# A change to a kernel

A Trainium2 kernel in raw Bass. Each change is traced through the code before it is run; then its result is given, and at the end why.

## The inputs

From the reference program:

~~~python
kernel_name = 'mk_flamingo_gated_d2_seqx_r8_1e4a97'
~~~

The reference program's inputs, by name, type and shape:

~~~text
x: float32 [16, 256, 128]
ctx_1024: float32 [16, 64, 128]
mask_BxS2_if1: int32 [16, 64]
mask_BxS2_ik0: int32 [16, 64]
g_xattn: float32 [2]
g_ffn: float32 [2]
L0_xattn_Wq: float32 [128, 128]
L0_xattn_Wk: float32 [128, 128]
L0_xattn_Wv: float32 [128, 128]
L0_xattn_Wo: float32 [128, 128]
L0_ffn_wqkv: float32 [2, 128, 1536]
L0_ffn_q_scale: float32 [2, 64]
L0_ffn_k_scale: float32 [2, 64]
L0_ffn_wo: float32 [2, 512, 128]
L0_ffn_ln_g: float32 [2, 128]
L0_ffn_ln_b: float32 [2, 128]
L0_ffn_w1: float32 [2, 128, 682]
L0_ffn_b1: float32 [2, 682]
L0_ffn_w2: float32 [2, 341, 128]
L0_ffn_b2: float32 [2, 128]
L1_xattn_Wq: float32 [128, 128]
L1_xattn_bq: float32 [128]
L1_xattn_Wk: float32 [128, 128]
L1_xattn_bk: float32 [128]
L1_xattn_Wv: float32 [128, 128]
L1_xattn_bv: float32 [128]
L1_xattn_Wfc: float32 [128, 128]
L1_xattn_bfc: float32 [128]
L1_ffn_router_w: float32 [8, 128]
L1_ffn_w1: float32 [128, 1536]
L1_ffn_w2: float32 [1536, 128]
~~~

## The kernel

This version passes the check below. Parts that the changes do not touch are left out, as marked.

~~~python
from contextlib import ExitStack
import numpy as np
import concourse.bass as bass
from concourse import mybir
F32 = mybir.dt.float32
F32R = mybir.dt.float32r
BF16 = mybir.dt.bfloat16
I32 = mybir.dt.int32
U32 = mybir.dt.uint32
ALU = mybir.AluOpType
ACT = mybir.ActivationFunctionType
AX_X = mybir.AxisListType.X
P = 128
D = 128
B, S, SC = 16, 256, 64
T = B * S // P
UPS = S // P
XH, XD = 16, 8
XP = XH // 2
HALF = D // 2
LH, LD, WIN = 8, 64, 64
LP = LH // 2
INNER = LH * LD
# ... lines 24 to 26 left out
EW = [128] * 4 + [256] * 4
E = len(EW)
CH = sum(EW) // P
UNROLL = 4
# ... lines 31 to 50 left out
def constants():
# ... lines 52 to 54 left out
    own = (p[:, None] % HALF // XD == np.arange(XH // 2)[None, :]).astype(f)
# ... lines 56 to 79 left out
def after(eng, sem, count):
    if count > 0:
        eng.wait_ge(sem, count)
def settle(eng, totals):
    for sem, count in totals:
        eng.wait_ge(sem, count)
class Shared:
    def __init__(self, nc, a, out, ctx):
        self.nc, self.a, self.out, self.ctx = nc, a, out, ctx
        def sb(name, cols, dt=F32, rows=P):
            return ctx.enter_context(nc.sbuf_tensor(name, [rows, cols], dt))
# ... lines 91 to 94 left out
        self.ident = c32[:, 0:P]
        o, nt = P, UPS * 2 * LD
        self.own, self.own_pad = c32[:, o:o + XH // 2], c32[:, o + XH // 2:o + XH]
# ... lines 98 to 115 left out
        self.kT = [sb(f"kT{l}", 2 * B * SC, F32R) for l in range(2)]
        self.vall = [sb(f"vall{l}", B * D) for l in range(2)]
# ... lines 118 to 125 left out
        self.w1, self.w2, self.rw = sb("w1", CH * P), sb("w2", CH * D), sb("rw", E)
        self.s_aw, self.s_mw, self.s_ew = (ctx.enter_context(nc.semaphore(i)) for i in ("aw", "mw", "ew"))
        self.n_aw, self.n_mw = 16 * 8, 16 * 13
    def sem(self, name):
        return self.ctx.enter_context(self.nc.semaphore(name))
def tok(t, n):
    return t[:, D * n:D * n + D]
# ... lines 133 to 142 left out
class Phase:
# ... lines 144 to 146 left out
    def sb(self, label, cols, dt=F32, rows=P):
        return self.mem.enter_context(self.g.nc.sbuf_tensor(f"{self.name}_{label}", [rows, cols], dt))
    def many(self, label, n, cols, dt=F32):
        return [self.sb(f"{label}{i}", cols, dt) for i in range(n)]
    def bank(self, label, at, n=1):
        with ExitStack() as mem:
            if at:
                mem.enter_context(self.g.nc.psum_tensor(f"{self.name}_{label}_below", [P, 512 * at], F32))
            return mem.enter_context(self.g.nc.psum_tensor(f"{self.name}_{label}", [P, 512 * n], F32))
    def take(self, pe, l, label):
        for sem, count in self.taken[l][label]:
            pe.wait_ge(sem, count)
# ... lines 159 to 181 left out
def load_expert_weights(sp, g):
    a = g.a
    sp.dma_start(g.w1[:, :], a["L1_ffn_w1"]).then_inc(g.s_ew, 16)
    sp.dma_start(g.rw[:, :], a["router_wT"]).then_inc(g.s_ew, 16)
    sp.dma_start(g.w2[:, :].rearrange("p (c d) -> p c d", d=D), a["L1_ffn_w2"].rearrange("(c p) d -> p c d", p=P))\
        .then_inc(g.s_ew, 16)
class Norm:
    def __init__(self, g, name):
        self.g = g
        self.s_st, self.s_rs, self.s_nm = (g.sem(f"{name}_{i}") for i in ("stats", "rstd", "norm"))
    def stats(self, v, k, t, src):
        after(v, self.s_nm, k - 1)
        v.bn_stats(t[:, 0:6], src).then_inc(self.s_st, 1)
        v.wait_ge(self.s_st, 2 * k + 1)
        v.bn_aggr(t[:, 6:8], t[:, 0:6]).then_inc(self.s_st, 1)
    def rstd(self, g, k, t):
        g.wait_ge(self.s_st, 2 * k + 2)
        after(g, self.s_nm, k - 1)
        g.tensor_scalar(t[:, 8:9], t[:, 7:8], 1e-5, None, ALU.add).then_inc(self.s_rs, 1)
        g.wait_ge(self.s_rs, 2 * k + 1)
        g.tensor_tensor(t[:, 9:10], t[:, 8:9], self.g.neg_half, ALU.pow).then_inc(self.s_rs, 1)
    def norm(self, v, k, t, dst, src):
        v.wait_ge(self.s_rs, 2 * k + 2)
        v.tensor_scalar(dst, src, t[:, 6:7], t[:, 9:10], ALU.subtract, ALU.mult).then_inc(self.s_nm, 1)
class Setup(Phase):
    def __init__(self, g):
        super().__init__(g, "c")
        self.s_key, self.s_val, self.s_id, self.s_tri, self.s_row0, self.s_row1, self.s_mc, self.s_g, self.s_val1, self.s_key1, \
            self.s_bq, self.s_rest, self.s_clear, self.s_tanh, self.s_c16, self.s_k, self.s_ks, self.s_kl, self.s_md, \
            self.s_bk, self.s_km, self.s_km0, self.s_mk, self.s_vp, self.s_ve, self.s_vq, self.s_v1, self.s_mr = (g.sem(f"c_{i}") for i in (
                "key", "val", "id", "tri", "row0", "row1", "mc", "g", "val1", "key1", "bq", "rest", "clear", "tanh", "c16", "k",
                "ks", "kl", "md", "bk", "km", "km0", "mk", "vp", "ve", "vq", "v1", "mr"))
        self.s_x = [g.sem(f"c_x{i}") for i in range(3)]
        self.s_wq, self.s_wo = [g.sem(f"c_wq{i}") for i in range(2)], [g.sem(f"c_wo{i}") for i in range(2)]
# ... lines 216 to 234 left out
    def sync(self, sp, l, s):
        g, a = self.g, self.g.a
        if s == -3:
# ... lines 238 to 245 left out
            for i in range(2):
                sp.dma_start(self.maskci[SC * i:SC * i + SC, :], a["mask0T"]).then_inc(self.s_mc, 16)
# ... lines 248 to 263 left out
    def product_k(self, pe, l, i):
        for j in range(2):
            at = slice(512 * j, 512 * j + 512)
# ... lines 267 to 309 left out
    def scalar(self, act, l, s):
# ... lines 311 to 314 left out
        if s in (3, 4):
            for q in (2 * s - 6, 2 * s - 5):
                act.wait_ge(self.s_vq, q + 1)
                act.activation(g.vall[1][:, 512 * q:512 * q + 512], self.ps_v1[q], ACT.Copy).then_inc(self.s_v1, 1)
# ... lines 319 to 325 left out
    def small_parts(self, v, l, i):
# ... lines 327 to 331 left out
        else:
            v.tensor_tensor(low, src, low, ALU.subtract).then_inc(self.s_kl, 1)
    def masked_v(self, v, q):
        g = self.g
        v.wait_ge(self.s_vp, q + 1)
        v.tensor_tensor(g.vall[0][:, 512 * q:512 * q + 512].rearrange("p (b d) -> p b d", d=D),
                        self.ps_v0[q].rearrange("p (b d) -> p b d", d=D),
                        self.maskw[:, 4 * q:4 * q + 4].unsqueeze(2).broadcast_to([P, 4, D]), ALU.mult).then_inc(self.s_ve, 1)
    def vector(self, v, l, s):
        g = self.g
        if s == -3:
# ... lines 343 to 346 left out
            for rows, to, at in ((slice(SC, P), slice(0, B), slice(0, B)), (slice(0, SC), slice(1, B), slice(0, B - 1)),
                                 (slice(0, SC), slice(0, 1), slice(B - 1, B))):
                v.tensor_scalar(self.maskw[rows, to], self.maskci[rows, at], 0.0, None, ALU.not_equal).then_inc(self.s_md, 1)
# ... lines 350 to 364 left out
    def pad_row(self, v, l):
        row = slice(HALF, HALF + 1)
        for i in range(2):
            v.tensor_scalar(self.g.kTm[row, B * SC * i:B * SC * i + B * SC], self.g.mask1[row, :] if l else self.maski[0][row, :], 0.0,
                            -1e10 * XD ** 0.5 if l else PADDED, ALU.is_equal, ALU.mult).then_inc(self.s_mk, 1)
    def gpsimd(self, p, l, s):
# ... lines 371 to 375 left out
        c, wait = divmod(s - 2 * T - 8, 3)
        if 0 <= c < 8 and not wait:
            at, keys = slice(512 * (c % 4), 512 * (c % 4) + 512), slice(512 * (c % 2), 512 * (c % 2) + 512)
# ... lines 379 to 381 left out
            after(p, self.s_km, c)
            if c < 4:
                k = g.kT[1][:, at]
                p.tensor_tensor(k, k, g.mask1[:, keys], ALU.mult).then_inc(self.s_km, 1)
            else:
                p.tensor_copy(g.kTm[0:HALF, at], g.kT[1][0:HALF, at]).then_inc(self.s_km, 1)
        if s == 4:
            p.wait_ge(self.s_rest, 32)
            p.tensor_copy(g.c16[:, :], self.c16f[:, :]).then_inc(self.s_c16, 1)
LAG = 8
class Cross(Phase):
    def __init__(self, g):
# ... lines 394 to 402 stand in the diff
        self.vpair = self.many("vpair", 2, XP * 32)
        self.e, self.eT = self.many("e", 2, XH * SC), self.many("eT", 2, XH * SC)
        self.od = self.many("od", 2, 2 * P)
        self.on, self.onT = self.many("on", 2, D), self.many("onT", 2, D)
        self.st, self.stat = self.many("st", 4, 32), self.many("stat", 2, 2 * XH)
        self.banks = []
        for l, (s, t, x, q, o, w) in enumerate(((0, 2, 4, 5, 6, 7), (4, 2, 6, 7, 0, 1))):
            self.banks.append([self.bank(f"ps_s{l}", s, 2), self.bank(f"ps_t{l}", t, 2), self.bank(f"ps_x{l}", x),
                               self.bank(f"ps_q{l}", q), self.bank(f"ps_o{l}", o), self.bank(f"ps_w{l}", w)])
    def rooted(self, l, n):
        return 3 * ((T + LAG) * l + n + 1)
    def sync(self, sp, l, s):
        if s == 0 and not l:
            for part in range(8):
                load_attention_weights(sp, self.g, 0, part)
            load_mlp_weights(sp, self.g, 0)
    def tensor(self, pe, l, s):
        g = self.g
        ps_s, ps_t, ps_x, ps_q, ps_o, ps_w = self.banks[l]
        n = s - 3
        if 0 <= n < T:
            k, b = T * l + n, n // 2
            pe.wait_ge(self.s_qc, k + 1)
# ... lines 426 to 437 stand in the diff
        n = s - 2
        if 0 <= n < T:
            k = T * l + n
            pe.wait_ge(self.s_hc, k + 1)
            after(pe, self.s_qc, k)
            after(pe, self.s_qr, k)
            if n == 0:
                self.take(pe, l, "q")
                pe.wait_ge(self.setup.s_wq[l], 32)
            for i in range(2):
                m = pe.matmul(ps_q[:, P * i:P * i + P], g.wq[l][:, P * i:P * i + P], self.hT[n % 2][:, :], start=True, stop=True)
            m.then_inc(self.s_q, 1)
        n = s - 6
        if 0 <= n < T:
            k = T * l + n
            pe.wait_ge(self.s_on, 2 * k + 2)
            after(pe, self.s_up, k)
            if n == 0:
                self.take(pe, l, "w")
            pe.transpose(ps_w[:, P:2 * P], self.on[n % 2][:, :], g.ident).then_inc(self.s_nt, 1)
        n = s - 5
        if 0 <= n < T:
# ... lines 460 to 463 left out
            if n == 0:
                self.take(pe, l, "o")
            for pair in range(XP):
                r, j = divmod(pair, 4)
# ... lines 468 to 471 left out
        if 0 <= n < T:
# ... lines 473 to 475 left out
            if n == 0:
                self.take(pe, l, "t")
            for i in range(XP):
                m = pe.transpose(ps_t[:, P * i:P * i + P], self.e[n % 2][:, P * i:P * i + P], g.ident)
            m.then_inc(self.s_t, 1)
        n = s - 5
        if 0 <= n < T:
            k = T * l + n
            pe.wait_ge(self.s_oc, k + 1)
            for r in range(2):
                m = pe.transpose(ps_o[:, 256 + P * r:256 + P * r + P], self.od[n % 2][:, P * r:P * r + P], g.ident)
            m.then_inc(self.s_ot, 1)
        n = s - 6
        if 0 <= n < T:
            k = T * l + n
            pe.wait_ge(self.s_nc, k + 1)
# ... lines 492 to 495 left out
        if 0 <= n < T:
            k = T * l + n
            pe.wait_ge(self.s_hn, k + 1)
            after(pe, self.s_hc, k)
# ... lines 500 to 502 left out
            pe.transpose(ps_x[:, 0:P], self.h[n % 2][:, :], g.ident).then_inc(self.s_h, 1)
    def scalar(self, act, l, s):
        g = self.g
        _, ps_t, ps_x, ps_q, ps_o, ps_w = self.banks[l]
        if s == -3:
            act.wait_ge(self.setup.s_tri, 16)
            for t in self.qlm:
                act.activation(t[HALF:P, :].rearrange("p (i t) -> p i t", i=2),
                               g.tri[HALF:P, :].unsqueeze(1).broadcast_to([HALF, 2, P]), ACT.Copy).then_inc(self.s_cr, 1)
            for t in self.khm:
                act.activation(t[HALF:P, :].rearrange("p (h k) -> p h k", k=SC),
                               g.causal[HALF:P, :].unsqueeze(1).broadcast_to([HALF, XH, SC]), ACT.Copy).then_inc(self.s_cr, 1)
        n = s - 1
        if 0 <= n < T:
            k, t = T * l + n, self.st[n % 4]
            act.wait_ge(self.s_rs, self.rooted(l, n))
            after(act, self.s_h, k - 1)
            act.activation(self.h[n % 2][:, :], tok(g.x, n), ACT.Identity, bias=t[:, 20:21], scale=t[:, 18:19]).then_inc(self.s_hn, 1)
        m = n - LAG
        if not l and 0 <= m < T:
            t = self.st[n % 4]
            act.wait_ge(self.s_rs, self.rooted(0, n))
            act.activation(tok(g.y, m), tok(g.x, m), ACT.Identity, bias=t[:, 21:22], scale=t[:, 19:20]).then_inc(self.s_yn, 1)
        n = s - 5
        if 0 <= n < T:
            k = T * l + n
            act.wait_ge(self.s_t, k + 1)
            after(act, self.s_o, k - 1)
            act.activation(self.eT[n % 2][:, :], ps_t[:, :], ACT.Copy).then_inc(self.s_tc, 1)
        n = s - 2
        if 0 <= n < T:
            k = T * l + n
            act.wait_ge(self.s_h, k + 1)
            after(act, self.s_q, k - 1)
            act.activation(self.hT[n % 2][:, :], ps_x[:, 0:P], ACT.Copy).then_inc(self.s_hc, 1)
        n = s - 4
        if 0 <= n < T:
            act.wait_ge(self.s_sm, 2 * (T * l + n) + 2)
            act.activation(self.e[n % 2][:, :], self.e[n % 2][:, :], ACT.Exp, scale=XD ** -0.5).then_inc(self.s_e, 1)
        n = s - 2
        if 0 <= n < T:
# ... lines 544 to 548 left out
            for i in range(2 if l else 1):
                at = slice(P * i, P * i + P) if l else slice(0, 2 * P)
                q = act.activation(self.qhh[n % 2][:, at], ps_q[:, at], ACT.Identity, bias=g.bq[:, i:i + 1] if l else 0.0)
            q.then_inc(self.s_qc, 1)
        n = s - 6
        if 0 <= n < T:
            k = T * l + n
            act.wait_ge(self.s_nt, k + 1)
            after(act, self.s_w, k - 1)
            act.activation(self.onT[n % 2][:, :], ps_w[:, P:2 * P], ACT.Identity, bias=g.bvc if l else 0.0).then_inc(self.s_nc, 1)
        n = s - 5
        if 0 <= n < T:
            k = T * l + n
            act.wait_ge(self.s_o, k + 1)
            after(act, self.s_ot, k - 1)
            act.activation(self.od[n % 2][:, :], ps_o[:, 0:2 * P], ACT.Copy).then_inc(self.s_oc, 1)
    def vector(self, v, l, s):
        g = self.g
        ps_s, _, _, ps_q, ps_o, ps_w = self.banks[l]
        if s == -3 and l:
            v.wait_ge(self.s_kb, T)
            self.setup.pad_row(v, 1)
        n = s - 4
        if 0 <= n < T:
# ... lines 573 to 580 stand in the diff
        if 0 <= n < T:
            k = T * l + n
            v.wait_ge(self.s_ot, k + 1)
            v.reciprocal(inv, o4[:, :, 16:18]).then_inc(self.s_on, 1)
        if 0 <= s - 7 < T:
            m = s - 7
            v.wait_ge(self.s_w, T * l + m + 1)
            if m == 0:
                v.wait_ge(self.setup.s_tanh, 1)
            if l:
                v.wait_ge(self.s_xb, m + 2)
            v.scalar_tensor_tensor(out=tok(g.x, m), in0=ps_w[:, 0:D], scalar=g.tg[:, l:l + 1], in1=tok(g.x, m),
                                   op0=ALU.mult, op1=ALU.add).then_inc(self.s_up, 1)
        if 0 <= n < T:
            k = T * l + n
            after(v, self.s_nt, k - 1)
            v.wait_ge(self.s_on, 2 * k + 1)
            v.tensor_tensor(self.on[n % 2][:, :].rearrange("p (r e d) -> p r e d", e=2, d=XD),
                            o4[:, :, 0:16].rearrange("p r (e d) -> p r e d", e=2),
                            inv.unsqueeze(3).broadcast_to([P, XP, 2, XD]), ALU.mult).then_inc(self.s_on, 1)
        n = s
        if 0 <= n < T:
            k, t = T * l + n, self.st[n % 4]
            if l:
                v.wait_ge(self.mlp.s_up, n + 1)
            elif n in self.setup.x_parts:
                v.wait_ge(self.setup.s_x[self.setup.x_parts.index(n)], 16)
            after(v, self.s_hn, k - 3)
            v.bn_stats(t[:, 0:6], tok(g.x, n)).then_inc(self.s_ln, 1)
            v.wait_ge(self.s_ln, 2 * k + 1)
            v.bn_aggr(t[:, 12:14], t[:, 0:6]).then_inc(self.s_ln, 1)
        n = s - 7
        if not l and 0 <= n < T:
            t = self.st[(n + LAG) % 4]
            v.wait_ge(self.s_up, n + 1)
            after(v, self.s_yn, n - 3)
            v.bn_stats(t[:, 6:12], tok(g.x, n)).then_inc(self.s_ly, 1)
            v.wait_ge(self.s_ly, 2 * n + 1)
            v.bn_aggr(t[:, 14:16], t[:, 6:12]).then_inc(self.s_ly, 1)
        n = s - 3
        if 0 <= n < T:
            k = T * l + n
            v.wait_ge(self.s_s, k + 1)
            v.tensor_reduce(self.stat[n % 2][:, 0:XH], ps_s[:, :].rearrange("p (h k) -> p h k", k=SC), AX_X, ALU.max, negate=True)\
                .then_inc(self.s_sm, 1)
        n = s - 2
        if 0 <= n < T:
# ... lines 628 to 630 left out
            up = slice(0, HALF)
            if l:
                for i in range(2):
                    at = slice(P * i, P * i + P)
                    q = v.scalar_tensor_tensor(out=self.qlm[n % 2][up, at], in0=ps_q[up, at], scalar=g.bq[up, i:i + 1],
                                               in1=self.qhh[n % 2][up, at], op0=ALU.add, op1=ALU.subtract)
            else:
                q = v.tensor_tensor(self.qlm[n % 2][up, :], ps_q[up, 0:2 * P], self.qhh[n % 2][up, :], ALU.subtract)
            q.then_inc(self.s_qr, 1)
    def roots(self, p, l, n):
        t, lo, hi = self.st[n % 4], 0 if n < T else 1, 2 if not l and n >= LAG else 1
        k = self.rooted(l, n) - 3
        both = t[:, 12:16].rearrange("p (a b) -> p a b", b=2)
        if n < T:
            p.wait_ge(self.s_ln, 2 * (T * l + n) + 2)
            after(p, self.s_hn, T * l + n - 3)
        if hi == 2:
            p.wait_ge(self.s_ly, 2 * (n - LAG) + 2)
            after(p, self.s_yn, n - LAG - 3)
        p.tensor_scalar(t[:, 16 + lo:16 + hi], both[:, lo:hi, 1], 1e-5, None, ALU.add).then_inc(self.s_rs, 1)
        p.wait_ge(self.s_rs, k + 1)
        p.tensor_tensor(t[:, 18 + lo:18 + hi], t[:, 16 + lo:16 + hi], self.g.neg_half.broadcast_to([P, hi - lo]), ALU.pow)\
            .then_inc(self.s_rs, 1)
        p.wait_ge(self.s_rs, k + 2)
        for i in range(lo, hi):
            m = p.tensor_scalar(t[:, 20 + i:21 + i], t[:, 12 + 2 * i:13 + 2 * i], t[:, 18 + i:19 + i], -1.0, ALU.mult, ALU.mult)
        m.then_inc(self.s_rs, 1)
    def gpsimd(self, p, l, s):
        g = self.g
        if s == -3:
# ... lines 661 to 663 left out
            if l:
                for t in self.vpair:
                    p.tensor_copy(t[:, :].rearrange("p (r c) -> p r c", c=32)[:, :, 16:18],
                                  g.halves.unsqueeze(1).broadcast_to([P, XP, 2])).then_inc(self.s_z, 1)
# ... lines 668 to 671 left out
        if l and s == -3:
            p.wait_ge(self.setup.s_wo[1], 32)
            p.wait_ge(self.setup.s_tanh, 1)
            p.tensor_scalar(g.bfc[:, :], g.bfc[:, :], g.tg[:, 1:2], None, ALU.mult).then_inc(self.s_xb, 1)
        n = s - 4
        if l and 0 <= n < T:
            p.wait_ge(self.s_xb, n + 1)
            p.wait_ge(self.s_hn, T + n + 1)
            p.tensor_tensor(tok(g.x, n), tok(g.x, n), g.bfc[:, :], ALU.add).then_inc(self.s_xb, 1)
        n = s - 3
        if 0 <= n < T and n % 2 == 0:
# ... lines 683 to 695 left out
            if not l:
                p.tensor_tensor(self.vpair[b % 2][:, :].rearrange("p (r c) -> p r c", c=32)[:, :, 16:18],
                                g.halves.unsqueeze(1).broadcast_to([P, XP, 2]),
                                g.maskc[:, b:b + 1].unsqueeze(2).broadcast_to([P, XP, 2]), ALU.mult).then_inc(self.s_vb, 1)
        n = s - 1
        if 0 <= n < T:
            k, b = T * l + n, n // 2
            blk, keys, own, rows = ((self.khm, g.kTm, g.own_pad, HALF + 1), (self.khl, g.kT[l], g.own, P))[n % 2]
# ... lines 704 to 729 left out
class Local(Phase):
    def __init__(self, g):
        super().__init__(g, "a")
        self.mem = g.ctx
        self.s_tab, self.s_z, self.s_h, self.s_hc, self.s_vc, self.s_t, self.s_kc, self.s_s, self.s_en, self.s_et, self.s_o, \
            self.s_oc, self.s_y, self.s_yc, self.s_qk, self.s_v, self.s_sq, self.s_r, self.s_ss, self.s_n, self.s_hr, \
            self.s_wh, self.s_wr, self.s_nq, self.s_qc, self.s_mx, self.s_e, self.s_ec = (g.sem(f"a_{i}") for i in (
                "tab", "z", "h", "hc", "vc", "t", "kc", "s", "en", "et", "o", "oc", "y", "yc", "qk", "v", "sq", "r", "ss", "n",
                "hr", "wh", "wr", "nq", "qc", "mx", "e", "ec"))
        self.s_d, self.s_vx = [g.sem(f"a_d{i}") for i in range(UNROLL)], [g.sem(f"a_vx{i}") for i in range(2)]
        nt = UPS * 2 * LD
        self.rtab = self.sb("rtab", 2 * nt)
        self.h = self.many("h", UNROLL, D)
        self.hT, self.hTr = self.many("hT", UNROLL, D, F32R), self.many("hTr", UNROLL, D, F32R)
        self.wqh, self.wqr = self.sb("wqh", 3 * INNER, F32R), self.sb("wqr", 3 * INNER, F32R)
        self.sq = self.sb("sq", 2 * INNER)
        self.rot, self.rot2 = self.many("rot", 2, 2 * INNER), self.sb("rot2", 2 * INNER)
        self.stat = self.many("stat", UNROLL, 64)
# ... lines 748 to 758 left out
    def sync(self, sp, l, s):
# ... lines 760 to 762 left out
        if 0 <= n < T:
# ... lines 764 to 766 left out
            else:
                sp.wait_ge(self.cross.s_yn, n + 1)
            after(sp, self.s_h, k - UNROLL + 1)
            load_shifted(sp, self.h, self.s_d, self.g.y, n, k)
        if s == 16 and l:
            sp.wait_ge(self.mlp.s_y, T)
# ... lines 773 to 781 left out
    def scores(self, pe, ps_s, pair, e, x, u, b):
        rows, at = slice(LD * e, LD * e + LD), P * (LP * e + pair)
        ky = self.kTr[b % 2][rows, S * pair:S * pair + S].rearrange("p (w k) -> p w k", k=WIN)
        own, other = local_keys(2 * u + x)
# ... lines 786 to 793 left out
    def tensor(self, pe, l, s):
        g = self.g
        ps_qk, ps_t, ps_a, ps_b, ps_s = self.banks[l]
        end = T * l + T
        if s == 0:
            if not l:
                settle(pe, self.setup.totals())
            pe.wait_ge(self.s_wh, l + 1)
# ... lines 802 to 811 left out
        if 0 <= n < T:
# ... lines 813 to 815 left out
            pe.wait_ge(self.s_hc, min(k + 7, end))
# ... lines 817 to 820 left out
            m.then_inc(self.s_y, 1)
# ... lines 822 to 838 left out
        if 0 <= n < T:
            k = T * l + n
            pe.wait_ge(self.s_hc, k + 1)
# ... lines 842 to 871 left out
        if 0 <= n < T:
# ... lines 873 to 878 left out
            for pair in range(LP):
                for x in range(2):
                    vv = self.vx[b % 2] if 2 * u + x == 2 else self.vt[n % UNROLL]
                    for e in range(2):
                        at = P * (LP * e + pair) + WIN * x
# ... lines 884 to 902 left out
    def scalar(self, act, l, s):
        g = self.g
        ps_qk, ps_t, ps_a, ps_b, ps_s = self.banks[l]
# ... lines 906 to 938 left out
        if 0 <= n < T:
            k, stat = T * l + n, self.stat[n % UNROLL]
# ... lines 941 to 954 left out
        if 0 <= n < T:
# ... lines 956 to 958 left out
            act.activation(self.eT[n % 2][:, :], ps_t[:, :], ACT.Copy).then_inc(self.s_ec, 1)
    def rotate(self, v, ps_qk, n, k, i):
        nt, at, u = UPS * 2 * LD, slice(INNER * i, INNER * i + INNER), n % 2
# ... lines 962 to 964 left out
        v.tensor_tensor(out1, qk, cos_.unsqueeze(1).broadcast_to([P, LH, LD]), ALU.mult).then_inc(self.s_r, 1)
        swapped = qk.rearrange("p h (o d) -> p h o d", o=2)[:, :, ::-1, :]
        v.tensor_tensor(out2.rearrange("p h (o d) -> p h o d", o=2), swapped,
                        sin_.rearrange("p (o d) -> p o d", o=2).unsqueeze(1).broadcast_to([P, LH, 2, LD // 2]), ALU.mult)\
            .then_inc(self.s_r, 1)
    def vector(self, v, l, s):
        g = self.g
        ps_qk, ps_t, ps_a, ps_b, ps_s = self.banks[l]
        nt = UPS * 2 * LD
# ... lines 974 to 983 left out
        if s == -2:
            v.wait_ge(self.s_wh, l + 1)
            v.tensor_tensor(self.wqr[:, :], g.wqkv[:, :], self.wqh[:, :], ALU.subtract).then_inc(self.s_wr, 1)
        n = s - 5
        if 0 <= n < T:
            k, stat = T * l + n, self.stat[n % UNROLL]
            v.wait_ge(self.s_e, 8 * k + 8)
            v.reciprocal(stat[:, 16:24], stat[:, 8:16]).then_inc(self.s_mx, 1)
        n = s - 7
        if 0 <= n < T:
            v.wait_ge(self.s_y, T * l + n + 1)
            v.tensor_tensor(tok(g.y, n), ps_a[:, 0:D], tok(g.y, n), ALU.add).then_inc(self.s_yc, 1)
        n = s - 2
        if 0 <= n < T:
            k = T * l + n
            v.wait_ge(self.s_sq, 2 * k + 2)
# ... lines 1000 to 1003 left out
        if 0 <= n < T:
            k, stat = T * l + n, self.stat[n % UNROLL]
# ... lines 1006 to 1011 left out
            v.tensor_tensor(stat[:, 24:32].rearrange("p (e r) -> p e r", e=2), stat[:, 0:8].rearrange("p (e r) -> p e r", e=2),
                            stat[:, 48:56].rearrange("p (r e) -> p e r", e=2), ALU.mult).then_inc(self.s_mx, 1)
        n = s - 3
        if 0 <= n < T:
            k = T * l + n
            v.wait_ge(self.s_t, k + 1)
# ... lines 1018 to 1020 left out
        if 0 <= n < T:
            k = T * l + n
            v.wait_ge(self.s_sq, 2 * k + 2)
# ... lines 1024 to 1033 left out
        if 0 <= n < T:
            k, r = T * l + n, n % UNROLL
            v.wait_ge(self.s_hc, k + 1)
            after(v, self.s_v, k - UNROLL + 1)
            v.tensor_tensor(self.hTr[r][:, :], ps_a[:, 0:P], self.hT[r][:, :], ALU.subtract).then_inc(self.s_hr, 1)
        n = s - 1
        if 0 <= n < T:
            k = T * l + n
            v.wait_ge(self.s_sq, 2 * k + 1)
# ... lines 1043 to 1046 left out
        if 0 <= n < T:
            k, r = T * l + n, self.rot[n % 2][:, 0:INNER]
            v.wait_ge(self.s_r, 4 * k + 2)
            v.tensor_tensor(r, r, self.rot2[:, 0:INNER], ALU.add).then_inc(self.s_nq, 1)
# ... lines 1051 to 1054 left out
    def gpsimd(self, p, l, s):
# ... lines 1056 to 1068 left out
        if 0 <= n < T:
# ... lines 1070 to 1075 left out
            p.tensor_tensor(t[:, 48:64], t[:, 32:48], g.neg_half.broadcast_to([P, 16]), ALU.pow).then_inc(self.s_n, 1)
            p.wait_ge(self.s_r, 4 * k + 4)
            p.tensor_tensor(r, r, self.rot2[:, INNER:], ALU.add).then_inc(self.s_n, 1)
        n = s - 2
        if 0 <= n < T:
# ... lines 1081 to 1083 left out
            p.tensor_tensor(r, r, t[:, 56:64].unsqueeze(2).broadcast_to([P, LH, LD]), ALU.mult).then_inc(self.s_n, 1)
class Mlp(Phase):
    def __init__(self, g):
        super().__init__(g, "f")
        self.mem = g.ctx
        self.s_z, self.s_t, self.s_hc, self.s_g, self.s_a, self.s_y, self.s_yc, self.s_gl, self.s_ac, self.s_up = (
            g.sem(f"f_{i}") for i in ("z", "t", "hc", "g", "a", "y", "yc", "gl", "ac", "up"))
        self.s_d = [g.sem(f"f_d{i}") for i in range(UNROLL)]
        self.ln = Norm(g, "f_ln")
        self.h, self.hn, self.hT = self.many("h", UNROLL, D), self.many("hn", 2, D), self.many("hT", 2, D)
        self.st = self.many("st", 2, 16)
# ... lines 1095 to 1108 left out
    def tensor(self, pe, l, s):
        g = self.g
        ps_x, ps_g, ps_a, ps_y = self.banks[l]
# ... lines 1112 to 1114 left out
        if 0 <= n < T:
            k, u = T * l + n, n % 2
            pe.wait_ge(self.ln.s_nm, k + 1)
# ... lines 1118 to 1120 left out
            pe.transpose(ps_x[u][:, 0:P], self.hn[u][:, :], g.ident).then_inc(self.s_t, 1)
        n = s - 7
        if 0 <= n < T:
# ... lines 1124 to 1132 left out
            m.then_inc(self.s_y, 1)
        n = s - 5
        if 0 <= n < T:
            k, u = T * l + n, n % 2
            pe.wait_ge(self.s_hc, k + 1)
# ... lines 1138 to 1151 left out
    def scalar(self, act, l, s):
        g = self.g
        ps_x, ps_g, ps_a, ps_y = self.banks[l]
        if s == 0:
            act.wait_ge(g.s_mw, g.n_mw * (l + 1))
        if s == 14 and not l:
            act.wait_ge(self.local.s_y, T)
# ... lines 1159 to 1163 left out
        if 0 <= n < T:
            k, u = T * l + n, n % 2
            act.wait_ge(self.s_t, k + 1)
            after(act, self.s_g, k - 1)
            after(act, self.s_a, k - 1)
            act.activation(self.hT[u][:, :], ps_x[u][:, 0:P], ACT.Identity, bias=g.vec[:, 1:2], scale=g.vec[:, 0:1])\
                .then_inc(self.s_hc, 1)
# ... lines 1171 to 1178 left out
    def vector(self, v, l, s):
        g = self.g
        ps_x, ps_g, ps_a, ps_y = self.banks[l]
# ... lines 1182 to 1185 left out
        if 0 <= n < T:
# ... lines 1187 to 1189 left out
            after(v, self.s_y, k - 1)
            for c, w in enumerate(HCH):
                at = slice(P * c, P * c + P)
                v.scalar_tensor_tensor(out=self.act[u][0:w, at], in0=ps_a[u][0:w, at], scalar=g.vec[0:w, 2 + c:3 + c],
                                       in1=self.gl[u][0:w, at], op0=ALU.add, op1=ALU.mult).then_inc(self.s_ac, 1)
        n = s - 3
        if 0 <= n < T:
            after(v, self.s_t, T * l + n - 1)
            self.ln.norm(v, T * l + n, self.st[n % 2], self.hn[n % 2][:, :], self.h[n % UNROLL][:, :])
        n = s - 9
        if l and 0 <= n < T:
            v.wait_ge(self.s_yc, T + n + 1)
            v.scalar_tensor_tensor(out=tok(g.x, n), in0=self.yo[n % 2][:, :], scalar=g.tg[:, 2:3], in1=tok(g.x, n),
                                   op0=ALU.mult, op1=ALU.add).then_inc(self.s_up, 1)
        n = s - 8
        if 0 <= n < T:
            v.wait_ge(self.s_y, T * l + n + 1)
            if l:
                after(v, self.s_up, n - 1)
            dst = self.yo[n % 2][:, :] if l else tok(g.y, n)
            v.tensor_tensor(dst, ps_y[n % 2][:, 0:D], tok(g.y, n), ALU.add).then_inc(self.s_yc, 1)
        n = s - 2
        if 0 <= n < T:
            k = T * l + n
            v.wait_ge(self.s_d[n % UNROLL], landed(k))
            self.ln.stats(v, k, self.st[n % 2], self.h[n % UNROLL][:, :])
    def clear(self, p):
        for t in self.h[::UPS]:
            p.memset(t[0:1, 64:D], 0.0).then_inc(self.s_z, 1)
        p.wait_ge(self.s_z, 2)
        for t in self.act:
            p.memset(t[64:P, 2 * P:3 * P], 1.0).then_inc(self.s_z, 1)
        p.wait_ge(self.s_z, 4)
    def gpsimd(self, p, l, s):
        n = s - 2
        if 0 <= n < T:
            self.ln.rstd(p, T * l + n, self.st[n % 2])
# ... lines 1227 to 1244 stand in the diff
        if n == T - 1:
# ... lines 1246 to 1341 stand in the diff
        if later:
            v.wait_ge(self.s_yw, 2 * n + 2)
            v.scalar_tensor_tensor(out=tok(g.x, n), in0=self.ys[n % 2][:, :], scalar=g.tg[:, 3:4], in1=tok(g.x, n),
                                   op0=ALU.mult, op1=ALU.add).then_inc(self.s_up, 1)
        if top:
            v.wait_ge(self.s_top, 6 * i + 4)
# ... lines 1348 to 1360 stand in the diff
            p.tensor_scalar(t[:, 24:32], g.iota, t[:, 16:17], t[:, 20:21], ALU.is_equal, ALU.mult).then_inc(self.s_comb, 1)
            p.wait_ge(self.s_comb, 4 * n + 2)
            p.tensor_scalar(t[:, 32:40], g.iota, t[:, 17:18], t[:, 21:22], ALU.is_equal, ALU.mult).then_inc(self.s_comb, 1)
            p.wait_ge(self.s_comb, 4 * n + 3)
            p.tensor_tensor(t[:, 40:48], t[:, 24:32], t[:, 32:40], ALU.add).then_inc(self.s_comb, 1)
def build(nc, a, out):
    with ExitStack() as ctx:
        g = Shared(nc, a, out, ctx)
        setup = Setup(g)
        setup.close()
        experts = Experts(g)
        experts.close()
# ... lines 1373 to 1375 left out
        cross = Cross(g)
        cross.close()
        cross.setup = local.setup = setup
        cross.mlp, local.cross, local.mlp, mlp.local, experts.cross = mlp, cross, mlp, local, cross
        cross.taken[0] = {"x": [], "q": [], "s": [(setup.s_ve, 4)], "t": [(setup.s_v1, 2)],
                          "o": [(setup.s_v1, 3)], "w": [(setup.s_v1, 4)]}
        local.taken[0] = {"a": [(cross.s_hc, T)], "qk": [(cross.s_sm, 2 * T)], "t": [(cross.s_tc, T)],
                          "b": [(cross.s_qc, T), (cross.s_qr, T)],
                          "s": [(cross.s_oc, T), (cross.s_on, 2 * T), (cross.s_nc, T), (cross.s_up, T)]}
        for l in range(2):
            k = T * (l + 1)
            mlp.taken[l] = {"x": [(local.s_sq, 2 * k), (local.s_r, 4 * k)], "g": [(local.s_e, 8 * k)],
                            "a": [(local.s_ec, k), (local.s_qc, k), (local.s_kc, k)],
                            "y": [(local.s_yc, k), (local.s_oc, k), (local.s_vc, k)] + [(s, k // 2) for s in local.s_vx]}
        local.taken[1] = {"qk": [(mlp.s_gl, 3 * T)], "a": [(mlp.s_hc, T)], "b": [(mlp.s_hc, T)], "t": [(mlp.s_ac, 3 * T)],
                          "s": [(mlp.s_yc, T)]}
        cross.taken[1] = {"x": [(mlp.s_hc, 2 * T)], "q": [(mlp.s_hc, 2 * T)], "s": [(mlp.s_gl, 6 * T)], "t": [(mlp.s_ac, 6 * T)],
                          "o": [(mlp.s_yc, 2 * T)], "w": [(mlp.s_yc, 2 * T)]}
        experts.taken[0] = {"x": [(cross.s_hc, 2 * T)], "r": [(cross.s_qc, 2 * T), (cross.s_qr, 2 * T)],
                            "h": [(cross.s_sm, 4 * T), (cross.s_oc, 2 * T), (cross.s_on, 4 * T)], "y": [(cross.s_tc, 2 * T)]}
        stages, start = [], 0
        for stage, l, later in ((setup, 0, 0), (cross, 0, 0), (local, 0, T + 3), (mlp, 0, T), (local, 1, T + 4), (mlp, 1, T),
# ... lines 1398 to 1430 stand in the diff
          "L1_xattn_bk", "L1_xattn_bv", "L1_xattn_bfc", "L1_ffn_w1", "L1_ffn_w2"]
_TRANSPOSED = {"L0_xattn_WqT": "L0_xattn_Wq", "L0_xattn_WkT": "L0_xattn_Wk", "L0_xattn_WvT": "L0_xattn_Wv",
               "L0_xattn_WoT": "L0_xattn_Wo", "L1_xattn_WqT": "L1_xattn_Wq", "L1_xattn_WkT": "L1_xattn_Wk",
               "L1_xattn_WvT": "L1_xattn_Wv", "L1_xattn_WfcT": "L1_xattn_Wfc", "router_wT": "L1_ffn_router_w"}
def kernel(**inputs):
    import concourse.bacc as _bacc
    from concourse.bass_utils import run_bass_kernel_spmd as _run
    nc = _bacc.Bacc("TRN2", target_bir_lowering=False, num_devices=1)
    arrays = {n: np.ascontiguousarray(inputs[n]) for n in _AS_IS}
    arrays.update({n: np.ascontiguousarray(np.asarray(inputs[m]).T) for n, m in _TRANSPOSED.items()})
    arrays["ctxT"] = np.ascontiguousarray(np.asarray(inputs["ctx_1024"]).reshape(B * SC, D).T)
# ... lines 1442 to 1452 left out
~~~

## The check

Each version is built for the chip and then run in the instruction-level simulator with its race detector on. The run must end, and the outputs must be finite and agree with the reference within bounds. A version can fail by a data race, a semaphore race, a deadlock, NaN or inf, wrong values, a read of memory that it has not written, or a refusal by the build. The simulator fills memory that was never written with NaN and refuses most reads of bytes that still belong to an earlier tile.

## Change 1, to the kernel above

~~~diff
--- before.py
+++ after.py
@@ -394,9 +394,9 @@
         super().__init__(g, "x")
         self.s_z, self.s_h, self.s_hc, self.s_q, self.s_qc, self.s_kb, self.s_cr, self.s_qr, self.s_vb, self.s_s, \
             self.s_e, self.s_t, self.s_tc, self.s_o, self.s_oc, self.s_w, self.s_up, self.s_sm, self.s_ot, self.s_on, \
-            self.s_nt, self.s_nc, self.s_ln, self.s_ly, self.s_rs, self.s_hn, self.s_yn, self.s_xb = (g.sem(f"x_{i}") for i in (
+            self.s_nt, self.s_nc, self.s_ln, self.s_ly, self.s_rs, self.s_hn, self.s_yn, self.s_xb, self.s_sh = (g.sem(f"x_{i}") for i in (
                 "z", "h", "hc", "q", "qc", "kb", "cr", "qr", "vb", "s", "e", "t", "tc", "o", "oc", "w", "up", "sm",
-                "ot", "on", "nt", "nc", "ln", "ly", "rs", "hn", "yn", "xb"))
+                "ot", "on", "nt", "nc", "ln", "ly", "rs", "hn", "yn", "xb", "sh"))
         self.khl, self.khm = self.many("khl", 2, XH * SC, F32R), self.many("khm", 2, XH * SC, F32R)
         self.qhh, self.qlm = self.many("qhh", 2, 2 * P, F32R), self.many("qlm", 2, 2 * P, F32R)
         self.h, self.hT = self.many("h", 2, D), self.many("hT", 2, D)
@@ -426,12 +426,17 @@
             pe.wait_ge(self.s_qr, k + 1)
             pe.wait_ge(self.s_kb, k + 2 - k % 2)
             pe.wait_ge(self.s_cr, 4 * (l + 1))
-            after(pe, self.s_sm, 2 * k)
+            if l:
+                after(pe, self.s_sh, n)
+            else:
+                after(pe, self.s_sm, 2 * k)
             if n == 0:
                 self.take(pe, l, "s")
             rows = HALF + 1 if l or n % 2 else P
             for i in range(2):
                 dst, at, half = ps_s[:, 512 * i:512 * i + 512], slice(512 * i, 512 * i + 512), slice(P * i, P * i + P)
+                if l and i:
+                    after(pe, self.s_sm, 2 * k)
                 pe.matmul(dst, self.qhh[n % 2][:, half], self.khl[b % 2][:, at], start=True, stop=False)
                 m = pe.matmul(dst, self.qlm[n % 2][0:rows, half], self.khm[b % 2][0:rows, at], start=False, stop=True)
             m.then_inc(self.s_s, 1)
@@ -573,8 +578,12 @@
             k = T * l + n
             v.wait_ge(self.s_sm, 2 * k + 1)
             after(v, self.s_t, k - 1)
-            v.tensor_tensor(self.e[n % 2][:, :].rearrange("p (h k) -> p h k", k=SC), ps_s[:, :].rearrange("p (h k) -> p h k", k=SC),
-                            self.stat[n % 2][:, 0:XH].unsqueeze(2).broadcast_to([P, XH, SC]), ALU.add).then_inc(self.s_sm, 1)
+            parts = 2 if l else 1
+            for i in range(parts):
+                at, heads = slice(512 * i, 512 * i + 1024 // parts), slice(XH // 2 * i, XH // 2 * i + XH // parts)
+                v.tensor_tensor(self.e[n % 2][:, at].rearrange("p (h k) -> p h k", k=SC), ps_s[:, at].rearrange("p (h k) -> p h k", k=SC),
+                                self.stat[n % 2][:, heads].unsqueeze(2).broadcast_to([P, XH // parts, SC]), ALU.add)\
+                    .then_inc(self.s_sm if i == parts - 1 else self.s_sh, 1)
         n = s - 6
         o4 = ps_o[:, 256:512].rearrange("p (r c) -> p r c", c=32)
         inv = self.stat[n % 2][:, XH:2 * XH].rearrange("p (r e) -> p r e", e=2)
@@ -1227,18 +1236,27 @@
 class Experts(Phase):
     def __init__(self, g):
         super().__init__(g, "m")
-        self.s_t, self.s_hc, self.s_r, self.s_p, self.s_y, self.s_up, self.s_h, self.s_re, self.s_sq, self.s_top, self.s_comb, \
-            self.s_yw, self.s_out = (g.sem(f"m_{i}") for i in (
-                "t", "hc", "r", "p", "y", "up", "h", "re", "sq", "top", "comb", "yw", "out"))
+        self.s_wh, self.s_wl, self.s_t, self.s_hc, self.s_hf, self.s_hl, self.s_r, self.s_p, self.s_y, self.s_up, self.s_h, \
+            self.s_re, self.s_sq, self.s_top, self.s_comb, self.s_yw, self.s_out = (g.sem(f"m_{i}") for i in (
+                "wh", "wl", "t", "hc", "hf", "hl", "r", "p", "y", "up", "h", "re", "sq", "top", "comb", "yw", "out"))
         self.ln = Norm(g, "m_ln")
-        self.h, self.hT, self.st = self.many("h", 2, D), self.many("hT", 2, D), self.many("st", 2, 16)
-        self.rt, self.ri = self.many("rt", 2, 64), self.many("ri", 2, E, U32)
-        self.up, self.yw, self.ys = self.many("up", 2, CH * P), self.many("yw", 2, E * D), self.many("ys", 2, D)
+        self.w1h, self.w1l = self.sb("w1h", CH * P, F32R), self.sb("w1l", CH * P, F32R)
+        self.h, self.st = self.many("h", 6, D), self.many("st", 2, 16)
+        keys = g.kT[0]
+        self.hTh, self.hTl = [keys[:, 0:512], keys[:, 512:1024]], [keys[:, 1024:1536], keys[:, 1536:2048]]
+        self.hT = self.sb("hT", 512)
+        self.probs, self.ri = self.sb("rt", 8 * 64), self.many("ri", 2, E, U32)
+        own = self.sb("up", CH * 512)
+        self.up = [[(g.y if c < 8 else g.vall[0])[:, 512 * (c % 8):512 * (c % 8) + 512] for c in range(CH)],
+                   [own[:, 512 * c:512 * c + 512] for c in range(CH)]]
+        self.yw, self.ys = self.sb("yw", E * D), self.many("ys", 2, D)
         self.ps_h = [self.bank(f"ps_h{i}", at) for i, at in enumerate((4, 5, 0))]
         self.ps_y, self.ps_x, self.ps_r = self.bank("ps_y", 2, 2), self.bank("ps_x", 6), self.bank("ps_r", 7)
+    def rt(self, n):
+        return self.probs[:, 64 * (n % 8):64 * (n % 8) + 64]
     def sync(self, sp, l, s):
         g = self.g
-        n = s - 5
+        n = s - 8
         if 0 <= n < T:
             sp.wait_ge(self.s_up, n + 1)
             sp.dma_start(g.out.rearrange("b s d -> (b s) d")[P * n:P * n + P, :], tok(g.x, n)).then_inc(self.s_out, 16)
@@ -1246,96 +1264,119 @@
             sp.wait_ge(self.s_out, 16 * T)
     def tensor(self, pe, l, s):
         g = self.g
-        if s == 0:
-            pe.wait_ge(g.s_ew, 48)
-        n = s - 2
-        if 0 <= n < T:
-            pe.wait_ge(self.ln.s_nm, n + 1)
-            after(pe, self.s_hc, n)
-            if n == 0:
+        b, r = divmod(s - 2, 4)
+        if 0 <= b < T // 4 and r == 0:
+            after(pe, self.s_hc, b)
+            after(pe, self.s_hf, b)
+            after(pe, self.s_hl, b)
+            if b == 0:
                 self.take(pe, l, "x")
-            pe.transpose(self.ps_x[:, 0:P], self.h[n % 2][:, :], g.ident).then_inc(self.s_t, 1)
-        n = s - 3
-        if 0 <= n < T:
-            pe.wait_ge(self.s_hc, n + 1)
-            after(pe, self.s_p, n)
-            if n == 0:
-                self.take(pe, l, "r")
-                self.take(pe, l, "h")
-            pe.matmul(self.ps_r[:, 0:E], self.hT[n % 2][:, :], g.rw[:, :], start=True, stop=True).then_inc(self.s_r, 1)
-            for b in range(CH // 4):
-                after(pe, self.s_re, 3 * (n - 1) + b + 1)
-                for i in range(4):
-                    c = 4 * b + i
-                    m = pe.matmul(self.ps_h[b][:, P * i:P * i + P], g.w1[:, P * c:P * c + P], self.hT[n % 2][:, :],
-                                  start=True, stop=True)
-                m.then_inc(self.s_h, 1)
-        n = s - 4
-        if 0 <= n < T:
-            pe.wait_ge(self.s_sq, 3 * n + 3)
+            for u in range(4):
+                n = 4 * b + u
+                pe.wait_ge(self.ln.s_nm, n + 1)
+                pe.transpose(self.ps_x[:, P * u:P * u + P], self.h[n % 6][:, :], g.ident).then_inc(self.s_t, 1)
+        b, r = divmod(s - 3, 4)
+        if 0 <= b < T // 4:
+            if r == 0:
+                pe.wait_ge(self.s_hf, b + 1)
+                after(pe, self.s_p, b)
+                if b == 0:
+                    pe.wait_ge(g.s_ew, 48)
+                    self.take(pe, l, "r")
+                for u in range(4):
+                    m = pe.matmul(self.ps_r[:, E * u:E * u + E], self.hT[:, P * u:P * u + P], g.rw[:, :], start=True, stop=True)
+                m.then_inc(self.s_r, 1)
+                pe.wait_ge(self.s_hc, b + 1)
+                pe.wait_ge(self.s_hl, b + 1)
+                if b == 0:
+                    pe.wait_ge(self.s_wh, 1)
+                    pe.wait_ge(self.s_wl, 1)
+                    self.take(pe, l, "h")
+            for i in range(3):
+                c = 3 * r + i
+                at = slice(P * c, P * c + P)
+                after(pe, self.s_re, CH * b + c - 2)
+                pe.matmul(self.ps_h[i][:, :], self.w1h[:, at], self.hTh[b % 2], start=True, stop=False)
+                pe.matmul(self.ps_h[i][:, :], self.w1h[:, at], self.hTl[b % 2], start=False, stop=False)
+                pe.matmul(self.ps_h[i][:, :], self.w1l[:, at], self.hTh[b % 2], start=False, stop=True).then_inc(self.s_h, 1)
+        n = s - 7
+        if 0 <= n < T:
+            b, u = divmod(n, 4)
+            pe.wait_ge(self.s_sq, CH * b + CH)
             after(pe, self.s_yw, 2 * (n - 1) + 1)
             if n == 0:
                 self.take(pe, l, "y")
             c = 0
             for e, w in enumerate(EW):
                 for i in range(w // P):
-                    m = pe.matmul(self.ps_y[:, D * e:D * e + D], self.up[n % 2][:, P * c:P * c + P], g.w2[:, D * c:D * c + D],
+                    m = pe.matmul(self.ps_y[:, D * e:D * e + D], self.up[b % 2][c][:, P * u:P * u + P], g.w2[:, D * c:D * c + D],
                                   start=(i == 0), stop=(i == w // P - 1))
                     c += 1
             m.then_inc(self.s_y, 1)
     def scalar(self, act, l, s):
-        n = s - 2
-        if 0 <= n < T:
-            act.wait_ge(self.s_t, n + 1)
-            after(act, self.s_r, n - 1)
-            after(act, self.s_h, 3 * (n - 1))
-            act.activation(self.hT[n % 2][:, :], self.ps_x[:, 0:P], ACT.Copy).then_inc(self.s_hc, 1)
-        n = s - 3
-        if 0 <= n < T:
-            up = self.up[n % 2]
-            act.wait_ge(self.s_r, n + 1)
-            after(act, self.s_top, 6 * (n - 1))
-            act.activation(self.rt[n % 2][:, 0:E], self.ps_r[:, 0:E], ACT.Sigmoid).then_inc(self.s_p, 1)
-            after(act, self.s_y, n - 1)
-            for b in range(CH // 4):
-                act.wait_ge(self.s_h, 3 * n + b + 1)
-                act.activation(up[:, 512 * b:512 * b + 512], self.ps_h[b][:, :], ACT.Relu).then_inc(self.s_re, 1)
-            for b in range(CH // 4):
-                act.wait_ge(self.s_re, 3 * n + b + 1)
-                r = up[:, 512 * b:512 * b + 512]
-                act.activation(r, r, ACT.Square).then_inc(self.s_sq, 1)
+        g = self.g
+        if s == 0:
+            act.wait_ge(g.s_ew, 48)
+            act.wait_ge(self.ln.s_nm, 1)
+            act.activation(self.w1h[:, :], g.w1[:, :], ACT.Copy).then_inc(self.s_wh, 1)
+        b, r = divmod(s - 2, 4)
+        if 0 <= b < T // 4 and r == 0:
+            act.wait_ge(self.s_t, 4 * b + 4)
+            after(act, self.s_h, CH * (b - 1))
+            act.activation(self.hTh[b % 2], self.ps_x[:, :], ACT.Copy).then_inc(self.s_hc, 1)
+            after(act, self.s_r, b)
+            act.activation(self.hT[:, :], self.ps_x[:, :], ACT.Copy).then_inc(self.s_hf, 1)
+        b, r = divmod(s - 3, 4)
+        if 0 <= b < T // 4:
+            if r == 0:
+                act.wait_ge(self.s_r, b + 1)
+                after(act, self.s_top, 6 * (4 * b - 4))
+                act.activation(self.probs[:, 256 * (b % 2):256 * (b % 2) + 256].rearrange("p (t c) -> p t c", c=64)[:, :, 0:E],
+                               self.ps_r[:, 0:4 * E].rearrange("p (t e) -> p t e", e=E), ACT.Sigmoid).then_inc(self.s_p, 1)
+                after(act, self.s_y, 4 * (b - 1))
+            for i in range(3):
+                c = 3 * r + i
+                act.wait_ge(self.s_h, CH * b + c + 1)
+                act.activation(self.up[b % 2][c], self.ps_h[i][:, :], ACT.Relu).then_inc(self.s_re, 1)
+            for i in range(3):
+                c = 3 * r + i
+                act.wait_ge(self.s_re, CH * b + c + 1)
+                act.activation(self.up[b % 2][c], self.up[b % 2][c], ACT.Square).then_inc(self.s_sq, 1)
     def vector(self, v, l, s):
         g = self.g
-        n, i = s - 5, s - 3
-        rt, t, ti = self.rt[n % 2], self.rt[i % 2], self.ri[i % 2]
+        if s == 0:
+            v.wait_ge(self.s_wh, 1)
+            v.tensor_tensor(self.w1l[:, :], g.w1[:, :], self.w1h[:, :], ALU.subtract).then_inc(self.s_wl, 1)
+        n, i = s - 8, s - 4
+        rt, t, ti = self.rt(n), self.rt(i), self.ri[i % 2]
         later, top = 0 <= n < T, 0 <= i < T
         if later:
             v.wait_ge(self.s_comb, 4 * n + 4)
             v.wait_ge(self.s_y, n + 1)
-            v.tensor_tensor(self.yw[n % 2][:, :].rearrange("p (e d) -> p e d", d=D),
+            v.tensor_tensor(self.yw[:, :].rearrange("p (e d) -> p e d", d=D),
                             self.ps_y[:, :].rearrange("p (e d) -> p e d", d=D),
                             rt[:, 40:48].unsqueeze(2).broadcast_to([P, E, D]), ALU.mult).then_inc(self.s_yw, 1)
         if top:
-            v.wait_ge(self.s_p, i + 1)
-            after(v, self.s_yw, 2 * (i - 2) + 1)
+            v.wait_ge(self.s_p, i // 4 + 1)
+            after(v, self.s_yw, 2 * (i - 8) + 1)
             v.max(t[:, 8:16], t[:, 0:E]).then_inc(self.s_top, 1)
-        if 0 <= s < T:
-            v.wait_ge(self.cross.s_up, T + s + 1)
-            self.ln.stats(v, s, self.st[s % 2], tok(g.x, s))
+        m = s + 3
+        if 0 <= m < T:
+            v.wait_ge(self.cross.s_up, T + m + 1)
+            self.ln.stats(v, m, self.st[m % 2], tok(g.x, m))
         if top:
             v.wait_ge(self.s_top, 6 * i + 1)
             v.max_index(ti[:, :], t[:, 8:16], t[:, 0:E]).then_inc(self.s_top, 1)
         if later:
             v.wait_ge(self.s_yw, 2 * n + 1)
-            v.reduce_sum(self.ys[n % 2][:, :], self.yw[n % 2][:, :].rearrange("p (e d) -> p d e", d=D), axis=AX_X)\
-                .then_inc(self.s_yw, 1)
+            v.reduce_sum(self.ys[n % 2][:, :], self.yw[:, :].rearrange("p (e d) -> p d e", d=D), axis=AX_X).then_inc(self.s_yw, 1)
         if top:
             v.wait_ge(self.s_top, 6 * i + 2)
             v.tensor_copy(t[:, 16:18], ti[:, 0:2]).then_inc(self.s_top, 1)
-        if 0 <= s - 1 < T:
-            m = s - 1
-            after(v, self.s_t, m - 1)
-            self.ln.norm(v, m, self.st[m % 2], self.h[m % 2][:, :], tok(g.x, m))
+        m = s + 2
+        if 0 <= m < T:
+            after(v, self.s_t, m - 5)
+            self.ln.norm(v, m, self.st[m % 2], self.h[m % 6][:, :], tok(g.x, m))
         if top:
             v.wait_ge(self.s_top, 6 * i + 3)
             v.tensor_tensor(t[:, 18:19], t[:, 8:9], t[:, 9:10], ALU.add).then_inc(self.s_top, 1)
@@ -1348,13 +1389,19 @@
             v.tensor_scalar(t[:, 18:19], t[:, 18:19], 1e-20, None, ALU.add).then_inc(self.s_top, 1)
             v.wait_ge(self.s_top, 6 * i + 5)
             v.reciprocal(t[:, 19:20], t[:, 18:19]).then_inc(self.s_top, 1)
+        b, r = divmod(s - 2, 4)
+        if 0 <= b < T // 4 and r == 0:
+            v.wait_ge(self.s_hc, b + 1)
+            after(v, self.s_h, CH * (b - 1))
+            v.tensor_tensor(self.hTl[b % 2], self.ps_x[:, :], self.hTh[b % 2], ALU.subtract).then_inc(self.s_hl, 1)
     def gpsimd(self, p, l, s):
         g = self.g
-        if 0 <= s < T:
-            self.ln.rstd(p, s, self.st[s % 2])
-        n = s - 4
-        if 0 <= n < T:
-            t = self.rt[n % 2]
+        m = s + 3
+        if 0 <= m < T:
+            self.ln.rstd(p, m, self.st[m % 2])
+        n = s - 5
+        if 0 <= n < T:
+            t = self.rt(n)
             p.wait_ge(self.s_top, 6 * n + 6)
             p.tensor_scalar(t[:, 20:22], t[:, 8:10], t[:, 19:20], None, ALU.mult).then_inc(self.s_comb, 1)
             p.wait_ge(self.s_comb, 4 * n + 1)
@@ -1398,33 +1445,39 @@
                                 (cross, 1, T + 3), (experts, 0, T + 3)):
             start += later
             stages.append((stage, l, start))
-        steps = range(-3, start + T + 6)
+        steps = range(-3, start + T + 9)
+        def turn(step):
+            live = [x for x in stages if x[2] - 15 <= step]
+            for j in (0, 3):
+                if stages[j + 2][2] - 3 <= step < stages[j + 2][2] + 8:
+                    return live
+            return reversed(stages)
         block = ctx.enter_context(nc.Block())
         @block.sync
         def _(sp):
             for step in steps:
-                for stage, l, start in reversed(stages):
+                for stage, l, start in turn(step):
                     stage.sync(sp, l, step - start)
         @block.tensor
         def _(pe):
             for step in steps:
-                for stage, l, start in reversed(stages):
+                for stage, l, start in turn(step):
                     stage.tensor(pe, l, step - start)
         @block.scalar
         def _(act):
             setup.loads(act)
             for step in steps:
-                for stage, l, start in reversed(stages):
+                for stage, l, start in turn(step):
                     stage.scalar(act, l, step - start)
         @block.vector
         def _(v):
             for step in steps:
-                for stage, l, start in reversed(stages):
+                for stage, l, start in turn(step):
                     stage.vector(v, l, step - start)
         @block.gpsimd
         def _(p):
             for step in steps:
-                for stage, l, start in reversed(stages):
+                for stage, l, start in turn(step):
                     stage.gpsimd(p, l, step - start)
 _AS_IS = ["x", "mask_BxS2_if1", "mask_BxS2_ik0", "g_xattn", "g_ffn", "L0_ffn_wqkv", "L0_ffn_q_scale", "L0_ffn_k_scale",
           "L0_ffn_wo", "L0_ffn_ln_g", "L0_ffn_ln_b", "L0_ffn_w1", "L0_ffn_b1", "L0_ffn_w2", "L0_ffn_b2", "L1_xattn_bq",
~~~

### Trace

1. The diff, hunk by hunk.
 - Cross init: adds semaphore `s_sh`.
 - Cross tensor: for l=1 the score matmuls wait per bank, `s_sh` for half 0 and `s_sm` for half 1.
 - Cross vector: for l=1 the max subtraction runs as two 512-column ops, counting `s_sh` then `s_sm`.
 - Experts init: split weights `w1h/w1l`; `h` x6; `hTh/hTl` inside `g.kT[0]`; one `hT`; `probs` with 8 slots; `up[0]` inside `g.y` and `g.vall[0]`; one `yw`; new semaphores wh, wl, hf, hl.
 - Experts sync/tensor/scalar/vector/gpsimd: batches of four tiles, new offsets.
 - build: steps end at `T + 9`; `turn` uses forward stage order in two windows.

2. Cross halves. T=32, XH*SC=1024. With `parts`=2, i=0 covers columns 0:512 and heads 0:8; i=1 covers 512:1024 and heads 8:16. With `parts`=1 it is 0:1024 and 0:16, as before. `s_sm` still rises by 2 per tile.
 - l=1, n=0: `after(.., 0)` is empty and `take(.."s")` covers the banks; half 1 waits `s_sm` >= 64, met by l=0.
 - n=5: half 0 waits `s_sh` >= 5, so tile 4's first half has been read, and its earlier reduce too by DVE order. Half 1 waits `s_sm` >= 74, tile 4 complete.
 - n=31: `s_sh` >= 31.
 PE may write bank 4 while DVE reads bank 5. The Trainium skill's PSUM page says different banks run clean. Exp waits 2k+2, counted by the second DVE op; that page calls the VectorE queue strict FIFO, so the first op is behind it.

3. Experts space. CH=12. Bytes per partition: w1h+w1l 12288, h 3072, st 128, hT 2048, rt 2048, ri 64, up 24576, yw 4096, ys 1024, sum 49344. Experts closes before later allocations. Lines 1373 to 1375 are left out, but Local's printed buffers and Mlp live in `g.ctx`. Local's printed buffers reach 37888, if Local comes first. The new region then lies mostly under Local and Mlp. Local and Mlp ended by about step 175; the starts are 0, 0, 35, 67, 103, 135, 170, 205, so Experts first writes at step 202.

4. Borrowed memory. `g.y` has 4096 columns: c=0..7 fill it; c=8..11 fill vall[0]'s 2048. Are readers of y gone? Mlp l=1 reads y before `s_yc`, then counts `s_up`; Cross l=1 waits `mlp.s_up` up to 32 at step 201. ACT writes y at step 208 behind PE, which is behind `ln.s_nm` from DVE after that wait. kT[0] is F32R with 2048 columns, used as `g.kT[l]` by l=0 only in the printed lines. Both bf-like split operands are written through F32R outputs, so the matmul pairs agree in dtype.

5. Norm pipeline. Stats of m at s=m-3, rstd the same step, norm at s=m-2. `after(v, s_t, m - 5)` frees h[m%6] (tile m-6 transposed gives count m-5). m=6 waits 1, given at s=2 by PE, while the norm is at s=4. m=31 waits 26; tile 25 is transposed at s=26, before s=29. Tile 4b+3 is normalized at s=4b+1, one step before its transpose.

6. Weight split. ACT at s=0 waits `g.s_ew` 48 and `s_nm` 1, then counts wh; DVE waits wh and counts wl; PE waits both at b=0. First reads are covered, and `g.w1` is landed for DVE through wh.

7. Batch buffers. ps_x: PE waits hc, hf and hl >= b before the next four transposes. hTh: b=1 waits nothing and takes a fresh buffer; b=2 waits `s_h` >= 12, all of batch 0; b=7 waits 72. hTl has the same wait. hT: `after(act, s_r, b)` is the previous router product. ps_r: `s_p` >= b.
 ps_h: chunk c waits `s_re` >= 12b+c-2, exactly the chunk three earlier. up[b%2]: `s_y` >= 4(b-1), last tile of batch b-2; for b=2, `s_y` >= 4, tile 3 at s=10, while ACT is at s=11.

8. Is ps_x read by two engines at once? ACT copies to hTh and counts `s_hc`, then copies the same bank to hT. Of ACT's two copies, DVE waits only for `s_hc` before `hTl`. So ACT's second read and DVE's read are unordered, same bank 6, all quadrants. Neither writes PSUM, so the bytes cannot change. But the PSUM page says ScalarE-read with VectorE-read on one bank and quadrant raises a collision on hardware. This is a true hazard on silicon. Whether the simulator's detector counts two reads as a bank conflict is not stated. Both reads end before PE's next write, through hf and hl. The finding stays open, as the main risk.

9. Router slots. Sigmoid of batch b waits `s_top` >= 6(4b-4), all tops up to tile 4b-5, the last user of those slots. Tops use `s_p` i//4+1: i=4 waits 2, given at s=7, and top runs at s=8. The slot's columns 8 and up are freed by `s_yw` >= 2(i-8)+1. Pool n=s-5 follows top by one step; DVE's `later` at n=s-8 follows pool by three.

10. Output. PE product n at s=n+7 waits `s_sq` 12b+12, complete at s=4b+6, then the first use is at 4b+7. Single `yw` is written again only by DVE, after its own wait for `s_yw` 2n+2, which its reduce counts. ps_y waits `s_yw` 2(n-1)+1. Sync n=31 runs at s=39; steps reach s=40, so the final `s_out` wait is issued.

11. Banks at handover. Experts x=6, r=7, y=2,3, h=4,5,0; Cross l=1 has x=6, q=7, t=2,3, s=4,5, o=0. The `taken` entries name matching counters. `s_on` 128 is reached at step 207, and PE asks at 208. `take("x")` asks at 207 for hc of step 203.

12. `turn`. Windows are steps 32..42 and 132..142. At step 32 the live stages have start <= 47, so setup, cross, local; at 142 everything up to mlp 1. A dropped stage has s below -15, where the printed branches do nothing. Forward order puts the earlier stage first on every engine alike; later stages wait on earlier ones, as with `cross.s_yn`, `settle` at step 35, and the `taken` waits. The one printed reverse wait, Local on `mlp.s_y` at step 119, is outside both windows. No cycle appears.

13. Weighing. Counters, slots and ends of loops close. The riskiest new access is `hTl` reading ps_x while ACT copies it to hT; its bytes are protected by PE's waits `after(pe, self.s_hf, b)` and `after(pe, self.s_hl, b)`. It would fail only if two overlapping reads count as a bank conflict in the check, which would be B. The forecast is a pass, with that reservation.

Verdict before the run: it passes the check (chance of passing: 66 in 100).

### Result

The version failed with a data race.

~~~text
PsumBankConflict: PSUM bank conflict (core 0): DVE READ(m_ps_x) and the earlier Activation READ(m_ps_x) both use PSUM bank 6, partitions 0-31, and nothing orders them: the earlier instruction is Activation instruction #1764 and engine DVE is only synchronized with Activation instructions through #1763.
Prior Instruction I-15782 : ACT Activation out=[dt.float32@m_hT_set:[[512, 128], [1, 512]]] in=[dt.float32@m_ps_x_set:[[512, 128], [1, 512]], 0, 1, 0] func=ActivationFunctionType.Copy  update:S[m_hf]++1
Current Instruction I-21102 : DVE TensorTensor wait:S[m_hc]>=1 out=[dt.float32r@kT0_set+1024:[[2048, 128], [1, 512]]] in=[dt.float32@m_ps_x_set:[[512, 128], [1, 512]], dt.float32r@kT0_set:[[2048, 128], [1, 512]]] op=AluOpType.subtract  update:S[m_hl]++1
~~~

## Trying a fix

Step 8 found this pair and left it open. Activation instruction #1764 is the `s_hf` copy (I-15782); the DVE subtraction waits `S[m_hc]>=1`, which reaches only #1763, the `hTh` copy. Both read `m_ps_x` in bank 6. The added DVE wait on `self.s_hc` stops one copy short: `s_hf` must be waited too.

~~~diff
--- before.py
+++ after.py
@@ -1393,4 +1393,5 @@
         if 0 <= b < T // 4 and r == 0:
             v.wait_ge(self.s_hc, b + 1)
+            v.wait_ge(self.s_hf, b + 1)
             after(v, self.s_h, CH * (b - 1))
             v.tensor_tensor(self.hTl[b % 2], self.ps_x[:, :], self.hTh[b % 2], ALU.subtract).then_inc(self.s_hl, 1)
~~~

With `s_hf` at b+1 both ACT reads of bank 6 precede the DVE read, and PE's `s_hl` wait keeps the next transposes and copies behind it. No cycle arises: the `s_hf` copy needs `s_r` at b, from the previous batch's router product at s=4b-1, while DVE asks at s=4b+2. No other printed Experts bank has two readers. A later batch, the borrowed buffers or the outputs could still hide a fault. Chance of passing: 88 in 100.

The patched version passed the check.

The run confirms that the missing order was the fault and that no second fault shows in the check; the patched version was not run on a chip. The patch cures it: DVE reads bank 6 only after both ACT copies. It gives up the overlap of the `hTl` subtraction with the `s_hf` copy. The `s_hc` wait kept beside it adds no order.

## Why change 1 failed

The deciding rule is in both the message and the Trainium skill's PSUM page: two engines must not access one bank and quadrant together, reads against reads included. Before the change ACT was the only reader of `ps_x`, and PE's wait on `s_hc` guarded its next write. The page measured such pairs on trn2, with `PSUM_COLLISION` and mostly wrong read data, so overlapping on a chip would do harm; this kernel was not run there.

The trace in hindsight. Step 8 found the exact pair, then left it open with "Whether the simulator's detector counts two reads as a bank conflict is not stated", and step 13 discounted it. The PSUM page cited in step 8 counts reads against reads as a collision, and the run reports that conflict as a data race. "Its bytes are protected" by PE's waits answers a different question: those waits order PE's next write, not the two readers.

Step 3's sums hold: the Experts items add up to 49344, and Local's printed buffers to 37888. The order of Local's allocation is assumed, so its conclusion about placement is conditional, as it says. Step 4's "bf-like" is loose wording; the split operands are F32R. Step 12 calls Local's wait on `mlp.s_y` at step 119 a reverse wait, but there the second Local stage waits for `T` counts, which the earlier first Mlp stage gives; the fault does not rest on this.

To carry over. When a change adds a second engine's access to a PSUM bank, check that each of its accesses is ordered, one way or the other, against every access of the other engine to that bank and quadrant. Two reads count as well as a read and a write.
